# A change to a kernel

A Trainium2 kernel in raw Bass. Each change is traced through the code before it is run; then its result is given, and at the end why.

## The inputs

From the reference program:

~~~python
kernel_name = 'mk_decoder_preln_d2_seqx_r8_617a9c'
~~~

The reference program's inputs, by name, type and shape:

~~~text
x: float32 [8, 256, 128]
ctx_1024: float32 [8, 256, 128]
mask_SxS2_ik0: int32 [256, 256]
L0_attn_A_real: float32 [128]
L0_attn_A_imag: float32 [128]
L0_attn_B: float32 [128, 128]
L0_attn_C: float32 [128, 128]
L0_xattn_Wq: float32 [128, 128]
L0_xattn_bq: float32 [128]
L0_xattn_Wk: float32 [128, 128]
L0_xattn_bk: float32 [128]
L0_xattn_Wv: float32 [128, 128]
L0_xattn_bv: float32 [128]
L0_xattn_Wo: float32 [128, 128]
L0_xattn_bo: float32 [128]
L0_ffn_Wg: float32 [128, 128]
L0_ffn_bg: float32 [128]
L0_ffn_We: float32 [8, 128, 128]
L0_ffn_be: float32 [8, 128]
L1_attn_bv_q: float32 [128]
L1_attn_bv_k: float32 [128]
L1_attn_bv_v: float32 [128]
L1_xattn_Wq: float32 [128, 128]
L1_xattn_bq: float32 [128]
L1_xattn_Wk: float32 [128, 128]
L1_xattn_bk: float32 [128]
L1_xattn_Wv: float32 [128, 128]
L1_xattn_bv: float32 [128]
L1_xattn_Wo: float32 [128, 128]
L1_xattn_bo: float32 [128]
L1_ffn_Wg: float32 [8, 128]
L1_ffn_W1: float32 [8, 256, 128]
L1_ffn_W2: float32 [8, 128, 256]
L1_ffn_W3: float32 [8, 256, 128]
~~~

## The kernel

This version passes the check below. Parts that the changes do not touch are left out, as marked.

~~~python
from contextlib import ExitStack
import concourse.bass as bass
from concourse import mybir
ALU = mybir.AluOpType
ACT = mybir.ActivationFunctionType
AX = mybir.AxisListType
F32 = mybir.dt.float32
BF16 = mybir.dt.bfloat16
I32 = mybir.dt.int32
U32 = mybir.dt.uint32
P = 128
B, S, D = 8, 256, 128
NT = B * S // P
H, HD = 16, 8
E = 8
HID = 256
CAP = B * S // E
LANES = 4
ROUNDS = B // LANES
NLN = 6
SCALE = 1.0 / float(HD) ** 0.5
BIG = -1.0e30
DT = 0.01
SPLITS = 6
MROW = SPLITS * HD
KROWS = MROW + 3
NTILE = 16
NQUAD = 4
def decoder(nc, a, out):
    ctx = ExitStack()
    with ctx:
        def sb(name, shape, dt=F32):
            return ctx.enter_context(nc.sbuf_tensor(name, shape, dt))
        def sem(name):
            return ctx.enter_context(nc.semaphore(name))
        def lanes(name, shape, dt=F32):
            return [sb(f"{name}{p}", shape, dt) for p in range(LANES)]
        def bank(name):
            return ctx.enter_context(nc.psum_tensor(name, [P, 512], F32))
        score_ps = [bank(f"score_ps{i}") for i in range(2)]
        st_ps = [bank(f"st_ps{i}") for i in range(2)]
        lane_ps = [bank(f"lane_ps{i}") for i in range(2)]
        o_ps, t_ps = bank("o_ps"), bank("t_ps")
        quad_ps = [o_ps, t_ps]
        banks = score_ps + st_ps + lane_ps + [o_ps, t_ps]
        work_ps = lane_ps + quad_ps
        value_ps = st_ps + score_ps
        def turn_bank(i):
            return (lane_ps + score_ps)[i % 4]
        def out_ps(p):
            return lane_ps[p % 2] if p < LANES - 1 else score_ps[0]
        ident = sb("ident", [P, P])
        identb = sb("identb", [P, P], BF16)
# ... lines 54 to 65 left out
        WQ, WK, WV, WO, SB, SC = 0, 2, 4, 6, 8, 9
# ... lines 67 to 71 left out
        CQ, CK, CAR, CAI, CSQ, CSK = 0, 2, 4, 5, 6, 7
# ... lines 73 to 148 left out
        V, DB, F = uthr[:, 0:1], uthr[:, 1:2], uthr[:, 2:5]
        shifted = [sb(f"shifted{i}", [P, 3], I32) for i in range(2)]
        cntb = sb("cntb", [P, 4], BF16)
        cand = [eq, cum, sel]
        m8 = ytmp[0][0:1, :]
        probs_b = probs_all[:, :, :].rearrange("p a n -> p (a n)").bitcast(BF16)
        hot_high = probs_b[:, 0:P * 16].rearrange("p (n k) -> p n k", k=16)
        hot_low = probs_b[:, P * 16:2 * P * 16].rearrange("p (n k) -> p n k", k=16)
        place = probs_b[:, 2 * P * 16:4 * P * 16].rearrange("p (v n k) -> p v n k", v=2, k=16)
        slot_i, high_i = ei[:, 0:P].bitcast(I32), t2[:, P:S].bitcast(I32)
        high_f, low_f = t2[:, 0:P], t1[:, P:S]
        idpair = sb("idpair", [16, 32 * E])
        idrows = sb("idrows", [16, E, 16], I32)
        ids = sb("ids", [P, 2 * E], I32)
        wslot = sb("wslot", [P, 2 * E])
        wlog = sb("wlog", [P, 2 * E])
        nm8 = sb("nm8", [P, E])
        rs8 = sb("rs8", [P, E])
        act1 = [probs_all[:, 8 + 2 * i:10 + 2 * i, :] for i in range(2)]
        hT = [probs_all[:, 12 + 2 * i:14 + 2 * i, :] for i in range(2)]
        ysc = [oT[i][:, :].rearrange("p (i c) -> p i c", i=2) for i in range(2)]
        def dram(name, shape, dt):
            return nc.dram_tensor(name, shape, dt, kind="Internal").ap()
        kscr = [[dram(f"kscr{l}{p}", (SPLITS, P, S), BF16) for p in range(LANES)] for l in range(2)]
        qscr = [dram(f"qscr{p}", (SPLITS, P, S), BF16) for p in range(LANES)]
        mscr = [dram(f"mscr{p}", (H, 3, S), BF16) for p in range(LANES)]
        idscr = dram("idscr", (E, CAP), I32)
        zrows = dram("zrows", (B * S, D), F32)
        ld_small, ld_x, ld_moe = sem("ld_small"), sem("ld_x"), sem("ld_moe")
        pool_const, pool_step = sem("pool_const"), sem("pool_step")
        act_setup, dve_setup = sem("act_setup"), sem("dve_setup")
        setup_ps, setup_act = sem("setup_ps"), sem("setup_act")
        dve_chain = sem("dve_chain")
        tab_sq, tab_pow = sem("tab_sq"), sem("tab_pow")
        ctx_ld = [sem(f"ctx_ld{p}") for p in range(LANES)]
        ctxT_psum, ctxT_ready = sem("ctxT_psum"), sem("ctxT_ready")
        k_raw = sem("k_raw")
        k_psum, k_split = sem("k_psum"), [sem(f"k_split{l}") for l in range(2)]
        v_psum, v_ready = sem("v_psum"), sem("v_ready")
        mv_psum, mv_ready = sem("mv_psum"), sem("mv_ready")
        k_stored = [sem(f"k_stored{p}") for p in range(LANES)]
        k_stacked = [sem(f"k_stacked{p}") for p in range(LANES)]
        ln_stats, ln_rstd, z_ready = sem("ln_stats"), sem("ln_rstd"), sem("z_ready")
        zT_psum, zT_ready = sem("zT_psum"), sem("zT_ready")
        w_psum, scan_done, h_ready = sem("w_psum"), sem("scan_done"), sem("h_ready")
        y_psum, resid = sem("y_psum"), sem("resid")
        q_psum, q_split = sem("q_psum"), sem("q_split")
        q_stored = [sem(f"q_stored{p}") for p in range(LANES)]
        q_stacked = [sem(f"q_stacked{p}") for p in range(LANES)]
        s_psum, s_maxed = sem("s_psum"), sem("s_maxed")
        mT_psum, m_split = sem("mT_psum"), sem("m_split")
        m_neg, emx_ready = sem("m_neg"), sem("emx_ready")
        m_stored = [sem(f"m_stored{p}") for p in range(LANES)]
        m_stacked = [sem(f"m_stacked{p}") for p in range(LANES)]
        st_psum, exp_done = sem("st_psum"), sem("exp_done")
        pv_done, o_evac = sem("pv_done"), sem("o_evac")
        t_psum, norm_done = sem("t_psum"), sem("norm_done")
        attT_psum, attT_ready = sem("attT_psum"), sem("attT_ready")
        lg_psum, lg_copied, lg_max, lg_exp = sem("lg_psum"), sem("lg_copied"), sem("lg_max"), sem("lg_exp")
        hot_ready, hotT_psum, hotT_ready = sem("hot_ready"), sem("hotT_psum"), sem("hotT_ready")
        bc_psum, zm_ready = sem("bc_psum"), sem("zm_ready")
        sign_ready, qb_ready, sg_psum = sem("sign_ready"), sem("qb_ready"), sem("sg_psum")
        tanh_done, aw_ready = sem("tanh_done"), sem("aw_ready")
        rows_out = sem("rows_out")
        zT6_psum, zT6_ready, gate_psum = sem("zT6_psum"), sem("zT6_ready"), sem("gate_psum")
        cmax_ready, cmaxT_psum, m8_ready, mbc_psum = sem("cmax_ready"), sem("cmaxT_psum"), sem("m8_ready"), sem("mbc_psum")
        nm_ready, gate_exp = sem("nm_ready"), sem("gate_exp")
        cnt_ready, tot_psum = sem("cnt_ready"), sem("tot_psum")
        ties_ready, ties_psum = sem("ties_ready"), sem("ties_psum")
        sel_ready, sel_psum = sem("sel_ready"), sem("sel_psum")
        pos_ready, pos_psum = sem("pos_ready"), sem("pos_psum")
        moe_turned, moe_wT = sem("moe_turned"), sem("moe_wT")
        hot_tiles, id_psum, idrows_ready = sem("hot_tiles"), sem("id_psum"), sem("idrows_ready")
        ids_stored, ids_ready = sem("ids_stored"), sem("ids_ready")
        ws_added = sem("ws_added")
        gathered = [sem(f"gathered{i}") for i in range(2 * E)]
        xgT_psum, xgT_ready, ws_psum, wslot_ready = sem("xgT_psum"), sem("xgT_ready"), sem("ws_psum"), sem("wslot_ready")
        up_psum, silu_done, hT_ready = sem("up_psum"), sem("silu_done"), sem("hT_ready")
        down_psum, y_ready = sem("down_psum"), sem("y_ready")
        scattered = [sem(f"scattered{i}") for i in range(2)]
        block = ctx.enter_context(nc.Block())
        def nth(r, p, n=1, k=None):
            return (LANES * r + p) * n + (n if k is None else k)
        def nth_ln(r, i, p):
            return r * NLN * LANES + i * LANES + p + 1
        def nth_zp(r, i, p):
            return r * (NLN - 1) * LANES + i * LANES + p + 1
        def y_no(r, i, p):
            return (r * 5 + i) * LANES + p + 1
        def tile_no(r, l, p, u):
            return ((r * 2 + l) * LANES + p) * NTILE + u
        def wait(eng, s, v):
            if isinstance(v, int) and v <= 0:
                return
            eng.wait_ge(s, v)
        AHEAD = ((0, 6), (6, 11), (11, 16), (16, 16))
        def head_at(h):
            return 64 * (h // 8), h % 8
        def xs(r, p):
            return x_all[:, bass.ds(2 * (LANES * r + p), 2), :] if not isinstance(r, int) else \
                x_all[:, 2 * (LANES * r + p):2 * (LANES * r + p) + 2, :]
        def z6s(r, p):
            t = 2 * (LANES * r + p)
            return z6[:, bass.ds(t, 2), :] if not isinstance(r, int) else z6[:, t:t + 2, :]
        def rounds(eng, body):
            body(0)
            for r in range(1, ROUNDS):
                body(r)
        turn = [([nat[:, i, :] for i in range(4 * j, 4 * j + 4)], wT[:, 4 * j:4 * j + 4, :]) for j in range(2)]
        turn.append(([nat[:, 8, :], nat[:, 9, :]], wT[:, 8:10, :]))
        NTURN = len(turn)
        turn_moe = []
        for src, dst in ((w1n, w1T), (w3n, w3T)):
            turn_moe += [([src[:, i, :] for i in range(4 * j, 4 * j + 4)], dst[:, 4 * j:4 * j + 4, :]) for j in range(4)]
        turn_moe += [([w2n[:, 2 * j + i // 2, P * (i % 2):P * (i % 2) + P] for i in range(4)],
                      w2T[:, 4 * j:4 * j + 4, :]) for j in range(4)]
        AHEAD_E = 4
        DIGITS = [(b, 2) for b in range(29, 0, -2)] + [(0, 1)]
        N_SMALL = 15 + 4 + 6 + 4
        @block.sync
        def _(sp):
            small = [
                (nat[:, WQ, :], a["L0_xattn_Wq"]), (nat[:, WQ + 1, :], a["L1_xattn_Wq"]),
                (nat[:, WK, :], a["L0_xattn_Wk"]), (nat[:, WK + 1, :], a["L1_xattn_Wk"]),
                (nat[:, WV, :], a["L0_xattn_Wv"]), (nat[:, WV + 1, :], a["L1_xattn_Wv"]),
                (nat[:, WO, :], a["L0_xattn_Wo"]), (nat[:, WO + 1, :], a["L1_xattn_Wo"]),
                (nat[:, SB, :], a["L0_attn_B"]), (nat[:, SC, :], a["L0_attn_C"]),
                (w_hash[:, :], a["L0_ffn_Wg"]), (w_exp[:, :, :], a["L0_ffn_We"].rearrange("e d f -> d e f")),
                (b_exp[:, :], a["L0_ffn_be"]), (wg_nat, a["L1_ffn_Wg"]),
                (maski, a["mask_SxS2_ik0"].rearrange("(t p) k -> p t k", p=P)),
            ]
            for i, n in enumerate(("L0_xattn_bq", "L1_xattn_bq", "L0_xattn_bk", "L1_xattn_bk")):
                small.append((qk_rows[:, i, :], a[n].rearrange("(o n) -> o n", o=1)))
            for i, n in enumerate(("L0_xattn_bv", "L1_xattn_bv", "L0_xattn_bo", "L1_xattn_bo", "L0_ffn_bg")):
                small.append((rows[0:1, i, :], a[n].rearrange("(o n) -> o n", o=1)))
            small.append((svrow, a["L1_attn_bv_v"].rearrange("(o n) -> o n", o=1)))
            for c, n in ((CAR, "L0_attn_A_real"), (CAI, "L0_attn_A_imag"), (CSQ, "L1_attn_bv_q"), (CSK, "L1_attn_bv_k")):
                small.append((cols[:, c:c + 1], a[n].rearrange("(n o) -> n o", o=1)))
            assert len(small) == N_SMALL
            for dst, src in small:
                sp.dma_start(dst, src).then_inc(ld_small, 16)
            sp.dma_start(x_all[:, :, :], a["x"].rearrange("b (t p) d -> p (b t) d", p=P)).then_inc(ld_x, 16)
            sp.dma_start(w1n[:, :, :], a["L1_ffn_W1"].rearrange("e (t p) c -> p (e t) c", p=P)).then_inc(ld_moe, 16)
            sp.dma_start(w3n[:, :, :], a["L1_ffn_W3"].rearrange("e (t p) c -> p (e t) c", p=P)).then_inc(ld_moe, 16)
            sp.dma_start(w2n[:, :, :], a["L1_ffn_W2"].rearrange("e c h -> c e h")).then_inc(ld_moe, 16)
            K_PARTS, Q_PARTS = ((0, 0, 0), (1, 1), (2,)), ((0, 1, 2), (0, 1), (0,))
            def store_parts(p, scr, plan, s):
                slot = 0
                for run in plan:
                    n = len(run)
                    src = parts[p][:, run[0]:run[0] + 1, :].to_broadcast([P, n, S]) if run[0] == run[-1] else \
                        parts[p][:, 0:n, :]
                    sp.dma_start(scr[slot:slot + n].rearrange("s p n -> p s n"), src).then_inc(s, 16)
                    slot += n
            def load_stack(dst, scr, s):
                rows_ = scr.rearrange("s (d e t) n -> e (s d) t n", d=HD, e=2)
                for e in range(2):
                    sp.dma_start(dst[64 * e:64 * e + MROW, :, :], rows_[e]).then_inc(s, 16)
            def stack_q(r, l, p):
                sp.wait_ge(q_stored[p], 16 * 3 * (2 * r + l + 1))
                load_stack(qst[p], qscr[p], q_stacked[p])
            def body(r):
                for p in range(LANES):
                    if r > 0:
                        sp.wait_ge(y_psum, y_no(r - 1, 3, p))
                    sp.dma_start(ctx_in[p][:, :, :],
                                 a["ctx_1024"][LANES * r + p].rearrange("(t p) d -> p t d", p=P)).then_inc(ctx_ld[p], 16)
                for l in range(2):
                    for p in range(LANES):
                        sp.wait_ge(k_split[l], nth(r, p))
                        store_parts(p, kscr[l][p], K_PARTS, k_stored[p])
                    for p in range(LANES):
                        sp.wait_ge(k_stored[p], 16 * 3 * (2 * r + l + 1))
                        sp.wait_ge(pool_const, 4)
                        load_stack(kst[l][p], kscr[l][p], k_stacked[p])
                for l in range(2):
                    for p in range(LANES):
                        sp.wait_ge(q_split, nth(r, p) + l * LANES + r * LANES)
                        store_parts(p, qscr[p], Q_PARTS, q_stored[p])
                        if p > 0:
                            stack_q(r, l, p - 1)
                    stack_q(r, l, LANES - 1)
                    for p in range(LANES):
                        sp.wait_ge(m_split, nth(r, p) + l * LANES + r * LANES)
                        sp.dma_start(mscr[p], mparts[p][:, :, :]).then_inc(m_stored[p], 16)
                        sp.wait_ge(m_stored[p], 16 * (2 * r + l + 1))
                        for e in range(2):
                            sp.dma_start(qst[p][64 * e + MROW:64 * e + KROWS, :, :],
                                         mscr[p][8 * e:8 * e + 8].rearrange("t j n -> j t n")).then_inc(m_stacked[p], 16)
            rounds(sp, body)
            sp.wait_ge(z_ready, NLN * B)
            sp.dma_start(zrows.rearrange("(t p) d -> p t d", p=P), z6[:, :, :]).then_inc(rows_out, 16)
# ... lines 341 to 350 left out
        def _(pool):
            n = [0]
            def step(ins):
                n[0] += 1
                ins.then_inc(pool_step, 1)
                pool.wait_ge(pool_step, n[0])
# ... lines 357 to 403 left out
            def norm(r, i, p):
                pool.wait_ge(ln_stats, nth_ln(r, i, p))
                pool.tensor_scalar(rstd[p][:, 6:8], mv[p][:, :, 0], -1.0, None, ALU.mult)
                step(pool.tensor_scalar(rstd[p][:, 0:2], mv[p][:, :, 1], 1e-5, None, ALU.add))
                ins = pool.tensor_tensor(rstd[p][:, 2:4], rstd[p][:, 0:2], rstd[p][:, 4:6], ALU.pow)
                if i != 3:
                    step(ins)
                    ins = pool.tensor_tensor(rstd[p][:, 6:8], rstd[p][:, 6:8], rstd[p][:, 2:4], ALU.mult)
                ins.then_inc(ln_rstd, 1)
            def split(r, p):
                pool.wait_ge(k_raw, nth(r, p))
                if r > 0:
                    pool.wait_ge(q_stored[p], 16 * 3 * 2 * r)
                src = ytmp[p][:, :]
                step(pool.tensor_copy(parts[p][:, 0, :], src))
                step(pool.tensor_tensor(rest[p][:, :], src, parts[p][:, 0, :], ALU.subtract))
                step(pool.tensor_copy(parts[p][:, 1, :], rest[p][:, :]))
                pool.tensor_tensor(parts[p][:, 2, :], rest[p][:, :], parts[p][:, 1, :], ALU.subtract).then_inc(k_split[0], 1)
            def body(r):
                for i in range(NLN):
                    for p in range(LANES):
                        norm(r, i, p)
                    if i == 0:
                        for p in range(LANES):
                            split(r, p)
                    if i == 1 and r == 0:
                        constants()
            rounds(pool, body)
            def gather(e):
                for k in (2 * e, 2 * e + 1):
                    pool.indirect_dma_start(out=xg[:, k, :], out_offset=None, in_=zrows[:, :],
                                            in_offset=bass.IndirectOffsetOnAxis(ap=ids[:, k:k + 1], axis=0)
                                            ).then_inc(gathered[k], 16)
            def scatter(e):
                pool.wait_ge(y_ready, e + 1)
                if e > 0:
                    pool.wait_ge(scattered[0], 16 * e)
                    pool.wait_ge(scattered[1], 16 * e)
                for i in range(2):
                    k = 2 * e + i
                    pool.indirect_dma_start(out=out.rearrange("b s d -> (b s) d"),
                                            out_offset=bass.IndirectOffsetOnAxis(ap=ids[:, k:k + 1], axis=0),
                                            in_=ysc[e % 2][:, i, :], in_offset=None, compute_op=ALU.add,
                                            ).then_inc(scattered[i], 16)
            pool.wait_ge(rows_out, 32)
            pool.wait_ge(ids_ready, 16)
            for e in range(AHEAD_E):
                gather(e)
            for e in range(E):
                scatter(e)
                if e + AHEAD_E < E:
                    gather(e + AHEAD_E)
        @block.scalar
        def _(act):
            def copy(o, i):
                return act.activation(o, i, ACT.Copy)
# ... lines 460 to 472 left out
            def norm_apply(r, i, p):
                o = z6s(r, p) if i == NLN - 1 else z[p]
                act.wait_ge(ln_rstd, nth_ln(r, i, p))
                for t in range(2):
                    ins = act.activation(o[:, t, :], xs(r, p)[:, t, :], ACT.Identity, bias=rstd[p][:, 6 + t:7 + t],
                                         scale=rstd[p][:, 2 + t:3 + t])
                ins.then_inc(z_ready, 1)
            def zt(r, i, p):
                act.wait_ge(zT_psum, nth_zp(r, i, p))
                copy(zT[p][:, :], work_ps[p][:, 0:S]).then_inc(zT_ready, 1)
            def exps(r, l, p, v):
                n = tile_no(r, l, p, v)
                act.wait_ge(st_psum, n + 1)
                wait(act, pv_done, (n // 4 if isinstance(n, int) else quad_no(r, l, p, v // 4)) - 1)
                act.activation(probs[v % 8][:, :, :], st_ps[v % 2][:, :], ACT.Exp, scale=SCALE).then_inc(exp_done, 1)
            def quad_no(r, l, p, q):
                return ((r * 2 + l) * LANES + p) * NQUAD + q
            def evac(r, l, p, q):
                n = quad_no(r, l, p, q)
                act.wait_ge(pv_done, n + 1)
                wait(act, t_psum, n - 1)
                copy(oT[q % 2][:, :], quad_ps[q % 2][:, 0:S]).then_inc(o_evac, 1)
            def turned_out(r, l, p):
                act.wait_ge(attT_psum, r * 2 * LANES + l * LANES + p + 1)
                copy(attT[p], out_ps(p)[:, 0:S]).then_inc(attT_ready, 1)
            def body(r):
# ... lines 499 to 503 left out
                def vals(p, l):
                    act.wait_ge(v_psum, r * 2 * LANES + l * LANES + p + 1)
                    copy(vx[l][p][:, :, :, 0:HD],
                         value_ps[p][:, 0:S].rearrange("p (t h d) -> p t h d", h=H, d=HD)).then_inc(v_ready, 1)
                for p in range(LANES):
                    act.wait_ge(k_psum, 2 * r * LANES + p + 1)
                    act.activation(ytmp[p][:, :], work_ps[p][:, S:2 * S], ACT.Identity,
                                   bias=cols[:, CK:CK + 1]).then_inc(k_raw, 1)
                for p in range(LANES):
                    vals(p, 0)
                for p in range(LANES):
                    zt(r, 0, p)
                for p in range(LANES):
                    vals(p, 1)
                for p in range(LANES):
                    act.wait_ge(mv_psum, nth(r, p))
                    copy(mvx[p][:, :, :, :], value_ps[p][:, 0:2 * H * 9]).then_inc(mv_ready, 1)
                for l in range(2):
                    if l == 1:
                        for p in range(LANES):
                            zt(r, 2, p)
                        for p in range(LANES):
                            act.wait_ge(lg_psum, nth(r, p))
                            copy(lexp[p][:, :, :], work_ps[p][:, S:2 * S]).then_inc(lg_copied, 1)
                        for p in range(LANES):
                            act.wait_ge(lg_max, nth(r, p))
                            for t in range(2):
                                ins = act.activation(th[p][:, P * t:P * t + P], lexp[p][:, t, :], ACT.Exp,
                                                     bias=lmax[p][:, 2 + t:3 + t], accum_out=lmax[p][:, 4 + t:5 + t])
                            ins.then_inc(lg_exp, 1)
                        for p in range(LANES):
                            act.wait_ge(hotT_psum, nth(r, p))
                            copy(hotT[p][:, :], work_ps[p][0:E, 0:S])
                            copy(hotTb[p][:, :], work_ps[p][0:E, 0:S]).then_inc(hotT_ready, 1)
                        for p in range(LANES):
                            act.wait_ge(zT_psum, nth_zp(r, 3, p))
                            act.activation(kb[p][:, :], work_ps[p][:, 0:S], ACT.Sign).then_inc(sign_ready, 1)
                        for p in range(LANES):
                            act.wait_ge(sg_psum, nth(r, p))
                            act.activation(th[p][:, :], work_ps[p][:, 0:384], ACT.Tanh,
                                           scale=2.0 / float(D) ** 0.5).then_inc(tanh_done, 1)
                    for p in range(LANES):
                        norm_apply(r, 1 + 3 * l, p)
                    for p in range(LANES):
                        zt(r, 1 + 3 * l, p)
                    for p in range(LANES):
                        if l == 1:
                            act.wait_ge(m_neg, nth(r, p))
                            act.activation(emx[p][:, :, :], emx[p][:, :, :], ACT.Exp).then_inc(emx_ready, 1)
                        for q in range(NQUAD):
                            for i in range(4):
                                exps(r, l, p, 4 * q + i)
                            if q == 0 and p > 0:
                                turned_out(r, l, p - 1)
                            if q >= 1:
                                evac(r, l, p, q - 1)
                        if p == LANES - 1:
                            for pp in range(LANES - 1):
                                norm_apply(r, 2 + 3 * l, pp)
                        evac(r, l, p, NQUAD - 1)
                    turned_out(r, l, LANES - 1)
                    norm_apply(r, 2 + 3 * l, LANES - 1)
            rounds(act, body)
            for j in range(4):
                act.wait_ge(zT6_psum, j + 1)
                copy(zT6[:, 4 * j:4 * j + 4, :], banks[j][:, :]).then_inc(zT6_ready, 1)
            act.wait_ge(nm_ready, 1)
            act.activation(ex[:, :], sc[:, :], ACT.Exp, bias=g[:, 2:3]).then_inc(gate_exp, 1)
            for i in range(len(turn_moe)):
                act.wait_ge(moe_turned, i + 1)
                copy(turn_moe[i][1], turn_bank(i)[:, :].rearrange("p (k n) -> p k n", n=P)).then_inc(moe_wT, 1)
            def turned_in(e):
                act.wait_ge(xgT_psum, e + 1)
                copy(xgT[:, 2 * e:2 * e + 2, :], lane_ps[e % 2][:, 0:S]).then_inc(xgT_ready, 1)
            def gated(e):
                act.wait_ge(up_psum, e + 1)
                if e >= 2:
                    act.wait_ge(hT_ready, e - 1)
                act.activation(act1[e % 2], score_ps[e % 2][:, :], ACT.Exp, scale=-1.0).then_inc(silu_done, 1)
                act.wait_ge(ws_added, e + 1)
                act.activation(wslot[:, 2 * e:2 * e + 2], wlog[:, 2 * e:2 * e + 2], ACT.Exp).then_inc(wslot_ready, 1)
            turned_in(0)
            for e in range(E):
                if e + 1 < E:
                    turned_in(e + 1)
                gated(e)
        @block.tensor
        def _(pe):
            mm = nc.tensor.matmul
            tr = nc.tensor.transpose
            pe.wait_ge(pool_const, 1)
            pe.wait_ge(ld_small, 16 * N_SMALL)
            for i, (srcs, _) in enumerate(turn):
                for k, s in enumerate(srcs):
                    ins = tr(banks[i][:, P * k:P * k + P], s, ident[:, :])
                ins.then_inc(setup_ps, 1)
            tr(o_ps[:, 0:E], wg_nat, ident[0:E, 0:E])
            pe.wait_ge(act_setup, 1)
            for i in range(4):
                mm(o_ps[:, E + i:E + i + 1], qk_perm[:, i, :], ones[0:1, 0:1], start=True, stop=True)
            mm(o_ps[:, 256:384], ones[0:1, :], svs, start=True, stop=True).then_inc(setup_ps, 1)
            pe.wait_ge(dve_setup, 1)
            for kt in range(2):
                for qt in range(2):
                    ins = tr(t_ps[:, S * kt + P * qt:S * kt + P * qt + P], mask[:, qt, P * kt:P * kt + P], ident[:, :])
            ins.then_inc(setup_ps, 1)
            pe.wait_ge(setup_act, NTURN)
            pe.wait_ge(dve_setup, 2)
            def quad_no(r, l, p, q):
                return ((r * 2 + l) * LANES + p) * NQUAD + q
            def zt(r, i, p):
                pe.wait_ge(z_ready, nth_ln(r, i, p))
                for t in range(2):
                    ins = tr(work_ps[p][:, P * t:P * t + P], z[p][:, t, :], ident[:, :])
                ins.then_inc(zT_psum, 1)
            def score_tile(r, l, p, u):
                n = tile_no(r, l, p, u)
                if u == 0:
                    if l == 0 and p == 0:
                        pe.wait_ge(mv_ready, LANES * (r + 1))
                    pe.wait_ge(q_stacked[p], 16 * 2 * (2 * r + l + 1))
                    if l == 0:
                        pe.wait_ge(k_stacked[p], 16 * 4 * (r + 1))
                wait(pe, s_maxed, n - 1)
                qt, pair = u // 8, u % 8
                for i in range(2):
                    r0, t = head_at(2 * pair + i)
                    ins = mm(score_ps[u % 2][:, S * i:S * i + S], qst[p][r0:r0 + MROW, t, P * qt:P * qt + P],
                             kst[l][p][r0:r0 + MROW, t, :], start=True, stop=True)
                ins.then_inc(s_psum, 1)
            def st_tile(r, l, p, v):
                n = tile_no(r, l, p, v)
                if v == 0:
                    pe.wait_ge(m_stacked[p], 16 * 2 * (2 * r + l + 1))
                wait(pe, exp_done, n - 1)
                pair, kt = v // 2, v % 2
                if l == 1:
                    mm(st_ps[v % 2][:, :], identb[:, :], mbias[:, kt, :].unsqueeze(1).to_broadcast([P, 2, S]),
                       start=True, stop=False)
                for i in range(2):
                    r0, t = head_at(2 * pair + i)
                    ins = mm(st_ps[v % 2][:, S * i:S * i + S], kst[l][p][r0:r0 + KROWS, t, P * kt:P * kt + P],
                             qst[p][r0:r0 + KROWS, t, :], start=(l == 0), stop=(l == 0 or i == 1))
                ins.then_inc(st_psum, 1)
            def values(r, l, p, q):
                n = quad_no(r, l, p, q)
                pe.wait_ge(exp_done, 4 * n + 4)
                if p == 0 and q == 0:
                    pe.wait_ge(q_split, (2 * r + l) * LANES + LANES)
                wait(pe, norm_done, n - 1)
                for kt in range(2):
                    for j in range(4):
                        h = 4 * q + j
                        ins = mm(quad_ps[q % 2][32 * j:32 * j + 9, 0:S], vx[l][p][:, kt, h, :],
# ... lines 658 to 660 left out
            def turn_out(r, l, p, q):
                n = quad_no(r, l, p, q)
                pe.wait_ge(o_evac, n + 1)
                for t in range(2):
                    ins = tr(quad_ps[q % 2][:, S + P * t:S + P * t + P], oT[q % 2][:, P * t:P * t + P], ident[:, :])
                ins.then_inc(t_psum, 1)
            def project(ps, lhs, w, brow, done):
                for t in range(2):
                    y = ps[:, S + P * t:S + P * t + P]
                    mm(y, ones[0:1, :], rows[0:1, brow, :], start=True, stop=False)
                    ins = mm(y, lhs[:, P * t:P * t + P], w, start=False, stop=True)
                ins.then_inc(done, 1)
# ... lines 673 to 679 left out
                def keys(p, l):
                    mm(work_ps[p][:, S:2 * S], wT[:, WK + l, :], ctxT[p], start=True, stop=True).then_inc(k_psum, 1)
                def vals(p, l):
                    for t in range(2):
                        v = value_ps[p][:, P * t:P * t + P]
                        mm(v, ones[0:1, :], rows[0:1, l, :], start=True, stop=False)
                        ins = mm(v, ctxT[p][:, P * t:P * t + P], wT[:, WV + l, :], start=False, stop=True)
                    ins.then_inc(v_psum, 1)
# ... lines 688 to 730 left out
            def nth_zt(r, i, p):
                return r * (NLN - 2) * LANES + (i - (1 if i > 3 else 0)) * LANES + p + 1
            def maxima(r, l, p):
                pe.wait_ge(s_maxed, tile_no(r, l, p, NTILE - 1) + 1)
                for t in range(2):
                    ins = tr(lane_ps[p % 2][0:H, P * t:P * t + P], mx[p][:, t, :], ident[:, :])
                ins.then_inc(mT_psum, 1)
            def turn_attention(r, l, p):
                pe.wait_ge(norm_done, quad_no(r, l, p, NQUAD - 1) + 1)
                for t in range(2):
                    ins = tr(out_ps(p)[:, P * t:P * t + P], att[p][:, t, :], ident[:, :])
                ins.then_inc(attT_psum, 1)
            def project_attention(r, l, p):
                pe.wait_ge(attT_ready, r * 2 * LANES + l * LANES + p + 1)
                project(out_ps(p), attT[p], wT[:, WO + l, :], 2 + l, y_psum)
# ... lines 746 to 793 left out
            def spread(r, p):
                pe.wait_ge(hotT_ready, nth(r, p))
                for e in range(E):
                    if p > 0 and e % 2 == 0:
                        pe.wait_ge(zm_ready, nth(r, p - 1, E // 2, e // 2 + 1))
                    ins = mm(banks[e // 2][:, S * (e % 2):S * (e % 2) + S], selb[:, e, :], hotTb[p],
                             start=True, stop=True)
                    if e % 2 == 1:
                        ins.then_inc(bc_psum, 1)
            def sign_attention(r):
                for p in range(LANES):
                    zt(r, 3, p)
                for p in range(LANES):
                    pe.wait_ge(qb_ready, nth(r, p))
                    mm(work_ps[p][:, 0:S], kb[p][:, 0:P], qb[p][:, :], start=True, stop=True)
                    mm(work_ps[p][:, S:S + P], kb[p][:, P:S], qb[p][:, P:S], start=True, stop=True).then_inc(sg_psum, 1)
                for p in range(LANES):
                    pe.wait_ge(aw_ready, nth(r, p))
                    mm(work_ps[p][:, S:S + P], aw[p][:, 0:P], z[p][:, 0, :], start=True, stop=True)
                    mm(work_ps[p][:, S + P:2 * S], aw[p][:, P:S], z[p][:, 0, :], start=True, stop=False)
                    mm(work_ps[p][:, S + P:2 * S], aw[p][:, S:384], z[p][:, 1, :], start=False, stop=True).then_inc(y_psum, 1)
# ... lines 815 to 850 left out
            for e in range(E):
                for c in range(NT):
                    n = E * c + e
                    ins = mm(st_ps[0][0:16, 32 * e:32 * e + 32].rearrange("p (v k) -> p v k", v=2), hot_high[:, n, :],
                             place[:, :, n, :], start=(c == 0), stop=(c == NT - 1))
            ins.then_inc(id_psum, 1)
            def down(e):
                pe.wait_ge(hT_ready, e + 1)
                if e >= 2:
                    pe.wait_ge(y_ready, e - 1)
                for i in range(2):
                    for t in range(2):
                        ins = mm(quad_ps[e % 2][:, P * i:P * i + P], hT[e % 2][:, t, P * i:P * i + P],
                                 w2T[:, 2 * e + t, :], start=(t == 0), stop=(t == 1))
                ins.then_inc(down_psum, 1)
            pe.wait_ge(moe_wT, len(turn_moe))
            def turn_in(e):
                for i in range(2):
                    pe.wait_ge(gathered[2 * e + i], 16)
                if e >= 2:
                    pe.wait_ge(ws_added, e - 1)
                for i in range(2):
                    ins = tr(lane_ps[e % 2][:, P * i:P * i + P], xg[:, 2 * e + i, :], ident[:, :])
                ins.then_inc(xgT_psum, 1)
            def score_again(e):
                pe.wait_ge(xgT_ready, e + 1)
                for i in range(2):
                    ins = mm(lane_ps[e % 2][:, S + i:S + i + 1], xgT[:, 2 * e + i, :], wg_pad[:, 120 + e:121 + e],
                             start=True, stop=True)
                ins.then_inc(ws_psum, 1)
            turn_in(0)
            for e in range(E):
# ... lines 883 to 885 left out
                if e >= 2:
                    pe.wait_ge(hT_ready, e - 1)
                for t in range(2):
                    mm(score_ps[e % 2][:, S * t:S * t + S], w1T[:, 2 * e + t, :], xgT[:, 2 * e:2 * e + 2, :],
                       start=True, stop=True)
                    ins = mm(st_ps[e % 2][:, S * t:S * t + S], w3T[:, 2 * e + t, :], xgT[:, 2 * e:2 * e + 2, :],
                             start=True, stop=True)
                ins.then_inc(up_psum, 1)
                if e >= 1:
                    down(e - 1)
            down(E - 1)
        @block.vector
        def _(dve):
            n = [0]
            def link(ins):
                n[0] += 1
                ins.then_inc(dve_chain, 1)
                dve.wait_ge(dve_chain, n[0])
            ts, tt, stt = dve.tensor_scalar, dve.tensor_tensor, dve.scalar_tensor_tensor
            dve.wait_ge(ld_small, 16 * N_SMALL)
            ts(mask[:, :, :], maski, 0.0, None, ALU.not_equal).then_inc(dve_setup, 1)
# ... lines 907 to 912 left out
            link(tt(v[T0], v[NI], v[NI], ALU.mult))
            link(stt(v[D2], v[DR], v[DR], v[T0], ALU.mult, ALU.add))
            link(dve.reciprocal(v[INV], v[D2]))
            link(ts(v[T1_], cols[:, CAR:CAR + 1], hdt, 1.0, ALU.mult, ALU.add))
            link(stt(v[T2_], v[T1_], v[DR], v[T0], ALU.mult, ALU.subtract))
            link(tt(v[AR], v[T2_], v[INV], ALU.mult))
            link(stt(v[AI], v[NI], 2.0, v[INV], ALU.mult, ALU.mult))
            rdt = DT ** 0.5
            link(stt(v[CR], v[DR], rdt, v[INV], ALU.mult, ALU.mult))
            link(stt(v[CI], v[NI], rdt, v[INV], ALU.mult, ALU.mult))
            link(tt(v[T0], v[AI], v[AI], ALU.mult))
            link(stt(v[T1_], v[AR], v[AR], v[T0], ALU.mult, ALU.add))
            link(ts(v[Z0], v[T1_], 0.0, None, ALU.is_equal))
            tt(v[M2], v[T1_], v[Z0], ALU.add).then_inc(tab_sq, 1)
# ... lines 927 to 936 left out
            def quad_no(r, l, p, q):
                return ((r * 2 + l) * LANES + p) * NQUAD + q
            def norm_stats(r, i, p):
                x = xs(r, p)
                wait(dve, z_ready, nth_ln(r, i, p) - LANES)
                dve.bn_stats(stat[p][:, 0, :], x[:, 0, :])
                link(dve.bn_stats(stat[p][:, 1, :], x[:, 1, :]))
                dve.bn_aggr(mv[p][:, 0, :], stat[p][:, 0, :])
                dve.bn_aggr(mv[p][:, 1, :], stat[p][:, 1, :]).then_inc(ln_stats, 1)
            def norm_apply(r, i, p):
                x = xs(r, p)
                dve.wait_ge(ln_rstd, nth_ln(r, i, p))
                for t in range(2):
                    ins = ts(z[p][:, t, :], x[:, t, :], mv[p][:, t, 0:1], rstd[p][:, 2 + t:3 + t], ALU.subtract, ALU.mult)
                ins.then_inc(z_ready, 1)
            def residual(r, i, p, ps):
                dve.wait_ge(y_psum, y_no(r, i, p))
                link(tt(xs(r, p), xs(r, p), ps[:, S:2 * S].rearrange("p (t d) -> p t d", t=2), ALU.add))
            def split(p, src, bias, done):
                link(ts(parts[p][:, 0, :], src, bias, None, ALU.add))
                link(stt(rest[p][:, :], src, bias, parts[p][:, 0, :], ALU.add, ALU.subtract))
                link(dve.tensor_copy(parts[p][:, 1, :], rest[p][:, :]))
                tt(parts[p][:, 2, :], rest[p][:, :], parts[p][:, 1, :], ALU.subtract).then_inc(done, 1)
            def maximum(r, l, p, u):
                k = tile_no(r, l, p, u)
                qt, pair = u // 8, u % 8
                dve.wait_ge(s_psum, k + 1)
                s2 = score_ps[u % 2][:, :].rearrange("p (i k) -> p i k", i=2)
                if l == 0:
                    dve.tensor_reduce(mx[p][:, qt, 2 * pair:2 * pair + 2], s2, AX.X, ALU.max).then_inc(s_maxed, 1)
# ... lines 967 to 972 left out
            def split_max(r, l, p):
                if l == 1:
                    dve.wait_ge(s_maxed, tile_no(r, l, p, NTILE - 1) + 1)
                    ts(emx[p][:, :, :], mx[p][:, :, :], -SCALE, -1.0e-9, ALU.mult, ALU.min).then_inc(m_neg, 1)
                dve.wait_ge(mT_psum, r * 2 * LANES + l * LANES + p + 1)
                src = lane_ps[p % 2][0:H, 0:S]
                link(ts(mparts[p][:, 0, :], src, -1.0, None, ALU.mult))
                link(stt(mrest[p][:, :], src, -1.0, mparts[p][:, 0, :], ALU.mult, ALU.subtract))
                link(dve.tensor_copy(mparts[p][:, 1, :], mrest[p][:, :]))
                tt(mparts[p][:, 2, :], mrest[p][:, :], mparts[p][:, 1, :], ALU.subtract).then_inc(m_split, 1)
            def normalise(r, l, p, q):
# ... lines 984 to 989 left out
                if l == 1:
# ... lines 991 to 994 left out
                    num, den = onum[:, :, :, 0:HD], onum[:, :, :, HD]
                link(dve.reciprocal(orec[:, :, :], den))
                tt(att[p][:, :, 32 * q:32 * q + 32].rearrange("p t (j d) -> p t j d", d=HD), num,
                   orec[:, :, :].unsqueeze(3).to_broadcast([P, 2, 4, HD]), ALU.mult).then_inc(norm_done, 1)
# ... lines 999 to 1035 left out
            def hashed_ffn(r):
                dve.wait_ge(pool_const, 5)
                for p in range(LANES):
# ... lines 1039 to 1042 left out
                    for t in range(2):
                        ins = stt(rest[p][:, P * t:P * t + P], lg[:, t, :], lmax[p][:, t:t + 1], iota_rev[:, :],
                                  ALU.is_ge, ALU.mult)
                    link(ins)
# ... lines 1047 to 1053 left out
                def select(p):
                    dve.wait_ge(lg_exp, nth(r, p))
                    dve.reciprocal(lmax[p][:, 6:8], lmax[p][:, 4:6])
                    for j in range(E // 2):
                        dve.wait_ge(bc_psum, nth(r, p, E // 2, j + 1))
                        if j == 0 and p >= 2:
                            dve.wait_ge(y_psum, y_no(r, 2, p - 2))
                        tt(zm[p % 2][:, 2 * j:2 * j + 2, :], zT[p][:, :].unsqueeze(1).to_broadcast([P, 2, S]),
                           banks[j][:, :].rearrange("p (i k) -> p i k", i=2), ALU.mult).then_inc(zm_ready, 1)
                def finish(p):
                    dve.wait_ge(y_psum, y_no(r, 2, p))
                    for t in range(2):
                        ins = ts(ytmp[p][:, P * t:P * t + P], work_ps[p][:, S + P * t:S + P * t + P], 0.0,
                                 lmax[p][:, 6 + t:7 + t], ALU.max, ALU.mult)
                    link(ins)
                    link(tt(xs(r, p), xs(r, p), ytmp[p][:, :].rearrange("p (t d) -> p t d", t=2), ALU.add))
                    norm_stats(r, 3, p)
# ... lines 1071 to 1075 left out
            def sign_attention(r):
# ... lines 1077 to 1081 left out
                for p in range(LANES):
                    dve.wait_ge(tanh_done, nth(r, p))
                    stt(aw[p][:, :], th[p][:, :], 1.0, halfmask[:, :], ALU.add, ALU.mult).then_inc(aw_ready, 1)
                for p in range(LANES):
                    dve.wait_ge(y_psum, y_no(r, 3, p))
# ... lines 1087 to 1123 left out
            link(tt(v[RS], v[RS], v[T0], ALU.mult))
            link(stt(v[UR], v[AR], v[RS], v[Z0], ALU.mult, ALU.add))
            link(tt(v[UI], v[AI], v[RS], ALU.mult))
            link(tt(v[T0], v[AI], v[UI], ALU.mult))
            link(stt(v[R], v[AR], v[UR], v[T0], ALU.mult, ALU.add))
            link(ts(rdec[:, :], rdec[:, :], v[R], None, ALU.mult))
            dve.memset(er[:, 0:1], 1.0)
            link(dve.memset(ei[:, 0:1], 0.0))
            w = 1
            while w < S:
                ts(stmp[:, 0:w], ei[:, 0:w], v[UI], None, ALU.mult)
                link(ts(stmp[:, P:P + w], er[:, 0:w], v[UI], None, ALU.mult))
                stt(er[:, w:2 * w], er[:, 0:w], v[UR], stmp[:, 0:w], ALU.mult, ALU.subtract)
                link(stt(ei[:, w:2 * w], ei[:, 0:w], v[UR], stmp[:, P:P + w], ALU.mult, ALU.add))
                tt(v[T0], v[UI], v[UI], ALU.mult)
                link(stt(v[T1_], v[UR], 2.0, v[UI], ALU.mult, ALU.mult))
                link(stt(v[UR], v[UR], v[UR], v[T0], ALU.mult, ALU.subtract))
                link(dve.tensor_copy(v[UI], v[T1_]))
                w *= 2
            link(ts(stmp, ei[:, :], v[CI], None, ALU.mult))
            link(stt(t1[:, :], er[:, :], v[CR], stmp, ALU.mult, ALU.subtract))
            link(ts(stmp, er[:, :], v[CI], None, ALU.mult))
            link(stt(t2[:, :], ei[:, :], v[CR], stmp, ALU.mult, ALU.add))
            ts(t2[:, :], t2[:, :], -1.0, None, ALU.mult)
            link(ts(esin[:, :], ei[:, :], -1.0, None, ALU.mult))
            rounds(dve, body)
            dve.wait_ge(gate_psum, 1)
            link(dve.tensor_copy(sc[:, :], o_ps[:, 0:P]))
            dve.tensor_reduce(g[:, 0:1], sc[:, :], AX.X, ALU.max).then_inc(cmax_ready, 1)
            dve.wait_ge(cmaxT_psum, 1)
            link(dve.tensor_reduce(m8[0:1, 0:E], t_ps[0:1, 0:P].rearrange("p (c e) -> p e c", e=E), AX.X, ALU.max))
            ts(m8[0:1, P:2 * P].rearrange("p (c e) -> p c e", e=E), m8[0:1, 0:E].unsqueeze(1).to_broadcast([1, NT, E]),
               -1.0, None, ALU.mult).then_inc(m8_ready, 1)
            dve.wait_ge(mbc_psum, 1)
            dve.tensor_copy(nm8[:, :], t_ps[:, 136:136 + E])
            dve.tensor_copy(g[:, 2:3], t_ps[:, 128:129]).then_inc(nm_ready, 1)
            room = float(CAP) - 0.5
            ts(eq[:, :], sc[:, :], 0.0, None, ALU.is_ge, ALU.add, accum_out=cntb[:, 0:1]).then_inc(cnt_ready, 1)
            ts(shifted[0][:, :], digits[:, :], DIGITS[0][0], None, ALU.logical_shift_left)
            dve.wait_ge(tot_psum, 1)
            link(ts(V, o_ps[:, 256:257], room, -1.0, ALU.is_lt, ALU.mult))
            for k, (b, width) in enumerate(DIGITS):
                width = 2 ** width - 1
                link(tt(F[:, 0:width], shifted[k % 2][:, 0:width], V.to_broadcast([P, width]), ALU.bitwise_xor))
                for j in range(width):
                    ins = ts(cand[j], sc[:, :], F[:, j:j + 1].bitcast(F32), None, ALU.is_ge, ALU.add,
                             accum_out=cntb[:, j:j + 1])
                ins.then_inc(cnt_ready, 1)
                if k + 1 < len(DIGITS):
                    ts(shifted[(k + 1) % 2][:, :], digits[:, :], DIGITS[k + 1][0], None, ALU.logical_shift_left)
                dve.wait_ge(tot_psum, k + 2)
                link(ts(g[:, 44:44 + width], o_ps[:, 256:256 + width], room, None, ALU.is_ge, ALU.add, accum_out=g[:, 47:48]))
                link(ts(DB, g[:, 47:48], float(2 ** b), None, ALU.mult))
                link(tt(V, V, DB, ALU.bitwise_xor))
            thr = V.bitcast(F32)
            ts(sel[:, :], sc[:, :], thr, None, ALU.is_gt, ALU.add, accum_out=g[:, 20:21])
            link(ts(eq[:, :], sc[:, :], thr, None, ALU.is_equal))
            dve.tensor_tensor_scan(cum[:, :], ones[:, :], eq[:, :], 0.0, ALU.mult, ALU.add).then_inc(ties_ready, 1)
            dve.wait_ge(ties_psum, 1)
            ts(g[:, 4:5], t_ps[:, 144:145], -1.0, float(CAP), ALU.mult, ALU.add)
            link(dve.tensor_copy(g[:, 5:6], t_ps[:, 148:149]))
            link(ts(cum[:, :], cum[:, :], g[:, 5:6], g[:, 4:5], ALU.add, ALU.is_le))
            link(tt(eq[:, :], eq[:, :], cum[:, :], ALU.mult))
            link(tt(sel[:, :], sel[:, :], eq[:, :], ALU.add))
            dve.wait_ge(gate_exp, 1)
            dve.tensor_tensor_scan(cum[:, :], ones[:, :], sel[:, :], 0.0, ALU.mult, ALU.add)
            link(dve.tensor_tensor_reduce(eq[:, :], ex[:, :], sel[:, :], 1.0, 0.0, ALU.mult, ALU.add, g[:, 22:23]))
            ts(g[:, 24:24 + E], emask[:, :], g[:, 22:23], None, ALU.mult).then_inc(sel_ready, 1)
            dve.wait_ge(sel_psum, 1)
            dve.reciprocal(rs8[:, :], t_ps[:, 160:160 + E])
            link(dve.tensor_copy(g[:, 6:7], t_ps[:, 152:153]))
            link(stt(pos[:, :], cum[:, :], g[:, 6:7], sel[:, :], ALU.add, ALU.mult))
            ts(pos[:, :], pos[:, :], -1.0, None, ALU.add).then_inc(pos_ready, 1)
            dve.wait_ge(pos_psum, 1)
            link(dve.tensor_copy(slot_i[:, :], t_ps[:, 256:384]))
            ts(high_i[:, :], slot_i[:, :], 4, None, ALU.arith_shift_right)
            link(ts(slot_i[:, :], slot_i[:, :], 15, None, ALU.bitwise_and))
            dve.tensor_copy(high_f, high_i[:, :])
            link(dve.tensor_copy(low_f, slot_i[:, :]))
            every = iota16[:, :].unsqueeze(1).to_broadcast([P, P, 16])
            tt(hot_high, high_f.unsqueeze(2).to_broadcast([P, P, 16]), every, ALU.is_equal)
            link(tt(hot_low, low_f.unsqueeze(2).to_broadcast([P, P, 16]), every, ALU.is_equal))
            ts(place[:, 0, :, :], hot_low, tokp[:, 0:1], None, ALU.mult)
            tt(place[:, 1, :, :].rearrange("p (c e) k -> p c (e k)", e=E), hot_low.rearrange("p (c e) k -> p c (e k)", e=E),
               tilec[:, :].unsqueeze(2).to_broadcast([P, NT, E * 16]), ALU.mult).then_inc(hot_tiles, 1)
            dve.wait_ge(id_psum, 1)
            link(dve.tensor_copy(idpair[:, :], st_ps[0][0:16, 0:32 * E]))
            pair = idpair[:, :].rearrange("p (e v k) -> p e v k", v=2, k=16)
            stt(idrows[:, :, :], pair[:, :, 1, :], float(P), pair[:, :, 0, :], ALU.mult, ALU.add).then_inc(idrows_ready, 1)
            def weigh(e):
                dve.wait_ge(down_psum, e + 1)
                dve.wait_ge(wslot_ready, e + 1)
                if e >= 2:
                    dve.wait_ge(scattered[0], 16 * (e - 1))
                    dve.wait_ge(scattered[1], 16 * (e - 1))
                for i in range(2):
                    ins = ts(ysc[e % 2][:, i, :], quad_ps[e % 2][:, P * i:P * i + P],
                             wslot[:, 2 * e + i:2 * e + i + 1], rs8[:, e:e + 1], ALU.mult, ALU.mult)
                ins.then_inc(y_ready, 1)
            for e in range(E):
                dve.wait_ge(ws_psum, e + 1)
                ts(wlog[:, 2 * e:2 * e + 2], lane_ps[e % 2][:, S:S + 2], nm8[:, e:e + 1], None, ALU.add).then_inc(ws_added, 1)
                dve.wait_ge(silu_done, e + 1)
                if e >= 2:
                    dve.wait_ge(down_psum, e - 1)
                link(ts(act1[e % 2], act1[e % 2], 1.0, None, ALU.add))
                link(dve.reciprocal(act1[e % 2], act1[e % 2]))
                link(tt(act1[e % 2], act1[e % 2], score_ps[e % 2][:, :].rearrange("p (t c) -> p t c", t=2), ALU.mult))
                tt(hT[e % 2], act1[e % 2], st_ps[e % 2][:, :].rearrange("p (t c) -> p t c", t=2), ALU.mult).then_inc(hT_ready, 1)
                if e >= 1:
                    weigh(e - 1)
            weigh(E - 1)
_INS = ["x", "ctx_1024", "mask_SxS2_ik0", "L0_attn_A_real", "L0_attn_A_imag", "L0_attn_B", "L0_attn_C",
        "L0_xattn_Wq", "L0_xattn_bq", "L0_xattn_Wk", "L0_xattn_bk", "L0_xattn_Wv", "L0_xattn_bv", "L0_xattn_Wo",
        "L0_xattn_bo", "L0_ffn_Wg", "L0_ffn_bg", "L0_ffn_We", "L0_ffn_be", "L1_attn_bv_q", "L1_attn_bv_k",
        "L1_attn_bv_v", "L1_xattn_Wq", "L1_xattn_bq", "L1_xattn_Wk", "L1_xattn_bk", "L1_xattn_Wv", "L1_xattn_bv",
        "L1_xattn_Wo", "L1_xattn_bo", "L1_ffn_Wg", "L1_ffn_W1", "L1_ffn_W2", "L1_ffn_W3"]
def kernel(**inputs):
    import numpy as _np
    import concourse.bacc as _bacc
    from concourse import mybir as _mybir
    from concourse.bass_utils import run_bass_kernel_spmd as _run
    nc = _bacc.Bacc("TRN2", target_bir_lowering=False, num_devices=1)
    arrays, aps = {}, {}
    for name in _INS:
        arr = _np.ascontiguousarray(inputs[name])
        arrays[f"in_{name}"] = arr
        aps[name] = nc.dram_tensor(f"in_{name}", arr.shape, _mybir.dt.from_np(arr.dtype), kind="ExternalInput").ap()
    out = nc.dram_tensor("out", (B, S, D), F32, kind="ExternalOutput").ap()
    decoder(nc, aps, out)
    r = _run(nc, [arrays], core_ids=[0])
    return r.results[0]["out"]
~~~

## The check

Each version is built for the chip and then run in the instruction-level simulator with its race detector on. The run must end, and the outputs must be finite and agree with the reference within bounds. A version can fail by a data race, a semaphore race, a deadlock, NaN or inf, wrong values, a read of memory that it has not written, or a refusal by the build. The simulator fills memory that was never written with NaN and refuses most reads of bytes that still belong to an earlier tile. The race detector takes semaphore waits and drains, with what follows from them, as order. Queue order serves between TensorE's matmuls and transposes, except in the row-tile case below; on another engine it does not order a compute instruction's write after an earlier compute instruction's read, whatever the distance. It also counts as data races, when nothing orders them, two engines on one PSUM bank and 32-partition quadrant, reads included; two matmuls from different row tiles of one tiling mode into one bank and quadrant; and two Pool instructions in which different Q7 cores both read or both write the same 16 partitions, the cores being counted from each operand's start partition. A wait on an engine's compute instruction covers its earlier compute instructions. Most reads of SBUF or PSUM bytes last written under another tensor's name are refused, padding included.

## Change 1, to the kernel above

~~~diff
--- before.py
+++ after.py
@@ -223,7 +223,7 @@
         ws_added = sem("ws_added")
         gathered = [sem(f"gathered{i}") for i in range(2 * E)]
         xgT_psum, xgT_ready, ws_psum, wslot_ready = sem("xgT_psum"), sem("xgT_ready"), sem("ws_psum"), sem("wslot_ready")
-        up_psum, silu_done, hT_ready = sem("up_psum"), sem("silu_done"), sem("hT_ready")
+        up_psum, tanh1_done, hT_ready = sem("up_psum"), sem("tanh1_done"), sem("hT_ready")
         down_psum, y_ready = sem("down_psum"), sem("y_ready")
         scattered = [sem(f"scattered{i}") for i in range(2)]
         block = ctx.enter_context(nc.Block())
@@ -262,7 +262,7 @@
             turn_moe += [([src[:, i, :] for i in range(4 * j, 4 * j + 4)], dst[:, 4 * j:4 * j + 4, :]) for j in range(4)]
         turn_moe += [([w2n[:, 2 * j + i // 2, P * (i % 2):P * (i % 2) + P] for i in range(4)],
                       w2T[:, 4 * j:4 * j + 4, :]) for j in range(4)]
-        AHEAD_E = 4
+        AHEAD_E = 3
         DIGITS = [(b, 2) for b in range(29, 0, -2)] + [(0, 1)]
         N_SMALL = 15 + 4 + 6 + 4
         @block.sync
@@ -579,7 +579,7 @@
                 act.wait_ge(up_psum, e + 1)
                 if e >= 2:
                     act.wait_ge(hT_ready, e - 1)
-                act.activation(act1[e % 2], score_ps[e % 2][:, :], ACT.Exp, scale=-1.0).then_inc(silu_done, 1)
+                act.activation(act1[e % 2], score_ps[e % 2][:, :], ACT.Tanh, scale=0.5).then_inc(tanh1_done, 1)
                 act.wait_ge(ws_added, e + 1)
                 act.activation(wslot[:, 2 * e:2 * e + 2], wlog[:, 2 * e:2 * e + 2], ACT.Exp).then_inc(wslot_ready, 1)
             turned_in(0)
@@ -1223,13 +1223,13 @@
             for e in range(E):
                 dve.wait_ge(ws_psum, e + 1)
                 ts(wlog[:, 2 * e:2 * e + 2], lane_ps[e % 2][:, S:S + 2], nm8[:, e:e + 1], None, ALU.add).then_inc(ws_added, 1)
-                dve.wait_ge(silu_done, e + 1)
+                dve.wait_ge(tanh1_done, e + 1)
                 if e >= 2:
                     dve.wait_ge(down_psum, e - 1)
-                link(ts(act1[e % 2], act1[e % 2], 1.0, None, ALU.add))
-                link(dve.reciprocal(act1[e % 2], act1[e % 2]))
-                link(tt(act1[e % 2], act1[e % 2], score_ps[e % 2][:, :].rearrange("p (t c) -> p t c", t=2), ALU.mult))
-                tt(hT[e % 2], act1[e % 2], st_ps[e % 2][:, :].rearrange("p (t c) -> p t c", t=2), ALU.mult).then_inc(hT_ready, 1)
+                link(stt(act1[e % 2], act1[e % 2], 1.0, score_ps[e % 2][:, :].rearrange("p (t c) -> p t c", t=2),
+                         ALU.add, ALU.mult))
+                stt(hT[e % 2], act1[e % 2], 0.5, st_ps[e % 2][:, :].rearrange("p (t c) -> p t c", t=2),
+                    ALU.mult, ALU.mult).then_inc(hT_ready, 1)
                 if e >= 1:
                     weigh(e - 1)
             weigh(E - 1)
~~~

### Trace

1. Hunks, in order.
   - Semaphores: `silu_done` becomes `tanh1_done`. The count of semaphores is unchanged.
   - `AHEAD_E` goes from 4 to 3. This moves the Pool issue points of `gather(e)`, which writes `xg[:, 2e]` and `xg[:, 2e+1]` and increments `gathered[2e]`, `gathered[2e+1]`.
   - `gated(e)` on ScalarE: Tanh with scale 0.5 replaces Exp with scale -1. It reads `score_ps[e % 2]` and writes `act1[e % 2]`.
   - VectorE expert loop: the wait is renamed. Add, reciprocal, multiply, multiply become two `stt` calls over `act1`, `score_ps`, `st_ps` and `hT`.

2. The semaphore name. Is any use of `silu_done` left behind? The printed uses were the declaration, the increment in `gated` and the VectorE wait, and the diff alters all three. `tanh1_done` differs from the existing `tanh_done`, so no increment from the attention round can meet the new wait. Its only increment is one per `gated(e)`, and the wait is `dve.wait_ge(tanh1_done, e + 1)`: 1 at e=0, 4 at e=3, 8 at e=7. There are eight increments from one engine, so the last wait can be met.

3. Gathers with 3 ahead. Could the shorter look-ahead close a cycle?
   - Pool order is now gather 0, 1, 2; scatter 0; gather 3; scatter 1; gather 4; and so on to scatter 4; gather 7; scatter 5, 6, 7. Every expert 0..7 is gathered once.
   - `scatter(e)` waits `y_ready >= e + 1`, which `weigh(e)` raises in VectorE trip e+1 (the last one after the loop). `weigh(e)` needs `down_psum >= e + 1`, and `down(e)` stands in TensorE trip e+1.
   - Three lines at the head of the TensorE loop are left out, so the exact place of `turn_in(e + 1)` and `score_again(e)` is not printed. ScalarE's printed loop runs `turned_in(e + 1)` before `gated(e)`. Also, `turn_in(e)` waits `ws_added >= e - 1`, a value that needs `score_again(e - 2)` issued earlier. Both fit a lead of one expert.

4. Hand run with that lead of one.
   - TensorE trip 0: `turn_in(0)` came before the loop, and `turn_in(1)` needs gather 1, issued at the start. Up 0 is issued.
   - Trip 1: `turn_in(2)` needs gather 2, also issued at the start, and `ws_added >= 1`, raised by VectorE trip 0. Then up 1 and `down(0)`, which needs `hT_ready >= 1`.
   - VectorE trip 1: `tanh1_done >= 2` comes from `gated(1)`, which stands after `turned_in(2)`, itself fed by `turn_in(2)` in TensorE trip 1. Then hT 1, then `weigh(0)` with `down_psum >= 1` and `wslot_ready >= 1`. `y_ready` becomes 1.
   - Pool: scatter 0 goes out, then gather 3. TensorE trip 2 needs gather 3 for `turn_in(3)`, and everything that led to it lay in trips 0 and 1. No cycle.

5. A middle trip and the last. TensorE trip 4 asks for gather 5, issued after scatter 2. That needs `weigh(2)` in VectorE trip 3, which needs `down(2)` in TensorE trip 3, before trip 4. TensorE trip 6 asks for gather 7, after scatter 4, which needs `weigh(4)` in VectorE trip 5 and `down(4)` in TensorE trip 5.
   In general gather e+1 rests on `weigh(e - 2)`, finished from trip e-1. A look-ahead of 2 would have rested on the current trip; 3 leaves exactly one trip of room.

6. Scatter waits inside that chain. `scatter(e)` for e>0 waits `scattered[i] >= 16 * e`, which earlier DMAs raise on completion. `weigh(e)` for e>=2 waits `16 * (e - 1)`, i.e. scatter e-2. For `weigh(4)` that is scatter 2, issued after `y_ready` 3 from `weigh(2)`. Gathers have no waits in front of them, so moving one past a scatter delays nothing VectorE needs. `xg` keeps a separate slot for each k from 0 to 15, and each `gathered[k]` has one increment of 16 against a wait of 16. A later issue overwrites nothing.

7. The activation. SiLU is x·sigmoid(x), and sigmoid(x) = (1 + tanh(x/2)) / 2. ScalarE computes func(scale·in + bias), so the instruction gives tanh(0.5x). The result feeds (t + 1)·x, then times 0.5, times the `w3` product: x·sigmoid(x)·u. The 0.5 appears once, as it should.
   For very negative x, t + 1 loses relative precision, but the absolute error is about 1e-7 times |x|, which is small. For large |x| the tanh saturates, so no infinity arises. Tables: the Trainium skill's page "ScalarE: Activation LUTs" lists tanh in `exp_and_others` alongside exp, so the neighbouring Exp on `wslot` is served too.

8. Operand rules of the `stt` calls. In the first, in0 is `act1` in SBUF and in1 is a view of `score_ps`; in the second, in1 is a view of `st_ps`. Each has one PSUM tensor input, which meets the limit on the "PSUM — Partial Sum Buffer" page. Both scalars are immediates.
   `act1[i]` is `probs_all[:, 8+2i:10+2i, :]`. `probs_b` covers 4·P·16 = 8192 bf16 elements, or 4096 fp32, agreeing with 16 rows of 256. The shapes are therefore [128, 2, 256] on both sides. The first call writes exactly where its in0 lies, element on element, so no shifted overlap arises.

9. Ordering of the `stt` calls. Does the second read a stale `act1`? The first is inside `link`, which increments `dve_chain` and waits for it, so the data has landed. Does VectorE read `score_ps[e % 2]` while ScalarE still reads that bank? The `tanh1_done` wait stands before both calls, and the increment is on the Tanh itself. That closes the bank conflict as well.

10. Reuse two experts later. TensorE writes `score_ps` and `st_ps` for e=2 after `hT_ready >= 1`, raised by the second `stt` of e=0; the linked first one finished before that. ScalarE rewrites `act1[0]` for e=2 after `hT_ready >= 1` too. VectorE writes `hT[0]` at e=2 after `down_psum >= 1`, which follows the reads in `down(0)`. At e=7 the same waits ask for 6, raised by expert 5 on the same slot.
    The removed reciprocal and add carried only `link` increments, and the counter `n` keeps pace with what is issued.

11. First write of `act1` over the old `place` bytes. TensorE reads `place` in the id matmuls, earlier on its queue than up 0, and MATMULs complete in order. ScalarE's `up_psum >= 1` therefore covers them, and the bytes that VectorE then reads are ScalarE's fresh ones under the same tensor.

12. Weighing. No fault was found in the arithmetic, operands, bank order or reuse. The riskiest place is the shorter gather look-ahead, closed by `for e in range(AHEAD_E): gather(e)` covering experts 0 to 2 before the first `scatter` wait, with one trip to spare under a lead of one. The unseen loop head is the residual doubt. The forecast is that the version passes.

Verdict before the run: it passes the check (chance of passing: 94 in 100).

### Result

The version passed the check.

## Why change 1 passed

A near version deadlocked:

~~~text
DeadlockException: Deadlock detected!
simulate(): machine quiescent with 12 timeline(s) still parked — deadlock:
  Core 0: DVE waits for PE, PE waits for PL, PL waits for DVE.
  Core 0: DVE is stuck at I-9130 (TensorScalarPtr, kernel.py:1225): ws_psum (Sem234) is 1 and must be >= 2. PE I-6313 (Matmult, kernel.py:878) would add 1, but comes 4 instructions after I-6308, where PE is stuck; 6 more instructions would add to it.
  Core 0: PE is stuck at I-6308 (EventSemaphore, just before kernel.py:873): gathered4 (Sem220) is 0 and must be >= 16. PL I-958 (DMACopy, kernel.py:434) would add 16, but comes 5 instructions after I-951, where PL is stuck.
[cut]
~~~

From that version to this one:

~~~diff
--- before.py
+++ after.py
@@ -263,5 +263,5 @@
         turn_moe += [([w2n[:, 2 * j + i // 2, P * (i % 2):P * (i % 2) + P] for i in range(4)],
                       w2T[:, 4 * j:4 * j + 4, :]) for j in range(4)]
-        AHEAD_E = 2
+        AHEAD_E = 3
         DIGITS = [(b, 2) for b in range(29, 0, -2)] + [(0, 1)]
         N_SMALL = 15 + 4 + 6 + 4
~~~

The version could most easily have broken in the look-ahead. The code decides it: `scatter(e)` begins with `pool.wait_ge(y_ready, e + 1)`, and every gather issued after it sits behind that wait on the Pool queue. `y_ready` 1 comes from `weigh(0)`, which VectorE issues only in its trip e=1, after `dve.wait_ge(ws_psum, e + 1)` has asked for 2.

The near version had `AHEAD_E = 2`, so only experts 0 and 1 were gathered before scatter 0. The message shows the ring: VectorE has `ws_psum` 1 and needs 2; the TensorE instruction that would add it lies behind the wait on `gathered4` (expert 2, k = 4); the Pool DMA I-958 that would raise it lies behind I-951, where Pool is stuck. That is likely scatter 0's `y_ready` wait, since Pool waits for DVE.

With `AHEAD_E = 3`, the line `for e in range(AHEAD_E):` issues gather 2 before any scatter wait, so this ring cannot close. Later gathers follow the pattern: gather e+1 stands after scatter e-2, whose `weigh(e - 2)` belongs to VectorE trip e-1, before the trip that needs gather e+1.

The Tanh form holds too: x·(tanh(x/2) + 1)·0.5 is SiLU, `link` orders the two `stt` calls, and each takes one PSUM tensor.

On a chip. No chip run of this version is shown, and a pass in the simulator leaves that open.

The trace in hindsight. The forecast was right. Step 5 decided it: a look-ahead of 2 rests on the current trip, and 3 leaves one trip of room; the near run bears this out.

Step 6 is false at "moving one past a scatter delays nothing VectorE needs". A gather behind a scatter is held by that scatter's `y_ready` wait, and VectorE needs gather e+1 through `xg`, `score_again` and `ws_psum`; the near version deadlocked this way.

Steps 3 to 5 rested on a left-out loop head and assumed a lead of one. The message supports that lead: the wait on `gathered4` comes before the matmul that raises `ws_psum` to 2. Step 7's error size of 1e-7 was a guess; the pass settles only that it lies within the bounds.

To carry over. When a look-ahead of gathers is shortened on a queue that also carries waiting scatters, find the expert whose gather first stands behind a scatter's wait, and check that the result the scatter waits for is produced without that gather.
